# A change to a kernel

A Trainium2 kernel in raw Bass for eight cores. Each change is traced through the code before it is run; then its result is given, and at the end why.

## The inputs

From the reference program:

~~~python
kernel_name = 'mk_decoder_preln_d1_seqx_r4_973a48'
~~~

The reference program's inputs, by name, type and shape, before any split over the cores:

~~~text
x: float32 [8, 512, 256]
ctx_1024: float32 [8, 512, 256]
L0_attn_W_in: float32 [768, 256]
L0_attn_W_out: float32 [256, 256]
L0_attn_f_w1: float32 [2, 64, 1]
L0_attn_f_b1: float32 [2, 64]
L0_attn_f_w2: float32 [2, 256, 64]
L0_attn_f_b2: float32 [2, 256]
L0_xattn_ifgate_w: float32 [16, 768]
L0_xattn_ifgate_b: float32 [16]
L0_xattn_outnorm_w: float32 [256]
L0_ffn_W1: float32 [1024, 256]
L0_ffn_b1: float32 [1024]
L0_ffn_W2: float32 [256, 1024]
L0_ffn_b2: float32 [256]
~~~

## The kernel

This version passes the check below. Parts that the changes do not touch are left out, as marked.

~~~python
from contextlib import ExitStack
import numpy as np
from concourse import mybir
F32 = mybir.dt.float32
F32R = mybir.dt.float32r
BF16 = mybir.dt.bfloat16
ALU = mybir.AluOpType
ACT = mybir.ActivationFunctionType
AX_X = mybir.AxisListType.X
P = 128
CORES = 8
L, D = 512, 256
NT = L // P
KT = D // P
HALF = L // 2
ORDER, HID = 2, 64
NFFT = 2 * L
FJ = 4
WORKED = (1, 0, 2, 3)
MATS = 12
NS = 2 * FJ
FC = NS * P
LN_EPS = 1e-5
NH, DH = 8, 32
HT = P // DH
# ... lines 26 to 36 left out
ROUND = 1.5 * 2.0**23
# ... lines 38 to 42 left out
EXPONENT_MASKED = (2, 6, 7)
# ... lines 44 to 47 left out
SCORE_BANKS = (0, 1, 4, 5)
VECTOR_SCORES = (0, 1, 6, 7)
SCALAR_SCORES = (2, 3, 4, 5)
# ... lines 51 to 64 left out
def transform_tables():
# ... lines 66 to 73 left out
    fwd = np.stack([m[:, j * P:(j + 1) * P] for m, j in mats], axis=1)
    w = np.full(FJ * P, 2.0 / NFFT)
    w[0] = 1.0 / NFFT
    inv = np.stack([(m * w)[:, j * P:(j + 1) * P].T for m, j in mats], axis=1)
# ... lines 78 to 81 left out
    sums = np.concatenate([hc[:, :HALF], hs[:, HALF:], nyq, 0 * nyq], axis=1)
    hs[:, 0] = 0.0
    diffs = np.concatenate([hc[:, HALF:], hs[:, :HALF]], axis=1)
    tile = lambda a: a.reshape(HALF // P, P, -1).transpose(1, 0, 2)
    t = np.arange(L)
    full_s = np.sin(2 * np.pi / NFFT * np.outer(t, k)).sum(0)
    fsum = full_s[HALF:].reshape(2, P).T
    f = lambda a: np.ascontiguousarray(a, dtype=np.float32)
    return f(fwd), f(inv), f(tile(sums)), f(tile(diffs)), f(fsum)
# ... lines 91 to 114 stand in the diff
        self.eng, self.sem, self.n = eng, sem, 0
    def mark(self, ins):
        self.n += 1
        ins.then_inc(self.sem, 1)
    def then(self, ins):
        self.mark(ins)
        self.eng.wait_ge(self.sem, self.n)
def decoder_layer(nc, t_in, c_in, out):
    main = ExitStack()
    with main:
        def put(stack, name, shape, dt=F32):
            return stack.enter_context(nc.sbuf_tensor(name, shape, dt))
        def sb(name, shape, dt=F32):
            return put(main, name, shape, dt)
        def sem(name):
            return main.enter_context(nc.semaphore(name))
        bank = [main.enter_context(nc.psum_tensor(f"bank{i}", [P, 512], F32)) for i in range(8)]
        res = sb("res", [P, NT, D])
# ... lines 133 to 141 left out
        rounder = sb("rounder", [P, 1])
        ident = sb("ident", [P, P])
        identb = sb("identb", [P, P], BF16)
        ones = sb("ones", [P, P])
        awake = sb("awake", [P, L], BF16)
        onesrow = sb("onesrow", [NH, L])
# ... lines 148 to 159 left out
        w2q = sb("w2q", [P, FT * D], F32R)
        qsum = sb("qsum", [P, 2])
        qden = sb("qden", [P, 2])
# ... lines 163 to 172 stand in the diff
        heads = sb("heads", [P, GV])
        pa = ExitStack()
        fspec = put(pa, "fspec", [P, FC])
# ... lines 176 to 181 stand in the diff
        inv = put(pa, "inv", [P, MATS, P])
        xn_t = put(pa, "xn_t", [P, KT, L])
        xf = put(pa, "xf", [P, 2, KT, 2, P])
        xff = put(pa, "xff", [P, 2, KT, 2, P])
        vg = put(pa, "vg", [P, 2, 2, 2, D])
        vf2 = put(pa, "vf2", [P, 2, 2, D])
        g2 = put(pa, "g2", [P, KT, L])
        eo = put(pa, "eo", [P, 2, 2, D])
        minus = put(pa, "minus", [P, 2, D])
# ... lines 191 to 200 stand in the diff
        xn = put(pw, "xn", [P, NT, D])
        pw.close()
        gm = put(pa, "gm", [P, 4, 2, D])
        prod = put(pa, "prod", [P, 2, 4, D])
        spec = put(pa, "spec", [P, 2, 2, D])
        pa.close()
        pb = ExitStack()
        qn = put(pb, "qn", [P, NT, D])
        q_t = put(pb, "q_t", [P, KT, L])
# ... lines 210 to 239 left out
        x3h = put(pc, "x3h", [P, KT, L], F32R)
        x3l = put(pc, "x3l", [P, KT, L], F32R)
        ff = put(pc, "ff", [P, 4, HALF])
        ffh = put(pc, "ffh", [P, 4, HALF], F32R)
        ffl = put(pc, "ffl", [P, 4, HALF], F32R)
        pc.close()
        own_v, own_p = sem("own_v"), sem("own_p")
        s_ldx = [sem(f"s_ldx{i}") for i in range(2)]
        s_ldf, s_ldsum, s_lddif, s_ldw2, s_win, s_fwd, s_inv, s_wout = (sem(n) for n in (
# ... lines 249 to 255 stand in the diff
        s_midp, s_mid, s_fs, s_fsa, s_fsv, s_filt, s_filta = (sem(n) for n in (
            "s_midp", "s_mid", "s_fs", "s_fsa", "s_fsv", "s_filt", "s_filta"))
        s_var, s_rstd = sem("s_var"), sem("s_rstd")
        s_xn, s_tp, s_xt, s_xtv, s_xf = sem("s_xn"), sem("s_tp"), sem("s_xt"), sem("s_xtv"), sem("s_xf")
        s_vp, s_va, s_vv = sem("s_vp"), sem("s_va"), sem("s_vv")
        s_f, s_m, s_fu, s_specc, s_specs, s_first, s_b = (sem(n) for n in (
            "s_f", "s_m", "s_fu", "s_specc", "s_specs", "s_first", "s_b"))
        s_e1, s_e2 = sem("s_e1"), sem("s_e2")
        s_gm, s_gmp, s_vsum, s_v1 = sem("s_gm"), sem("s_gmp"), sem("s_vsum"), sem("s_v1")
        s_g2p, s_g2 = sem("s_g2p"), sem("s_g2")
        s_minus, s_eo, s_v2, s_v2p, s_op, s_res = (sem(n) for n in ("s_minus", "s_eo", "s_v2", "s_v2p", "s_op", "s_res"))
        s_gathered = sem("s_gathered")
        s_qs, s_qp, s_qr, s_qa, s_qc, s_quant = (sem(n) for n in ("s_qs", "s_qp", "s_qr", "s_qa", "s_qc", "s_quant"))
        s_qn, s_qtp, s_qt, s_qtv, s_gp, s_th = (sem(n) for n in ("s_qn", "s_qtp", "s_qt", "s_qtv", "s_gp", "s_th"))
        s_fabs, s_fexp, s_fln, s_gi, s_lsg, s_rowi, s_rowf = (sem(n) for n in (
            "s_fabs", "s_fexp", "s_fln", "s_gi", "s_lsg", "s_rowi", "s_rowf"))
        s_sc, s_sca, s_scv, s_scm, s_aw, s_awh, s_mx, s_ms, s_split, s_aw0 = (sem(n) for n in (
            "s_sc", "s_sca", "s_scv", "s_scm", "s_aw", "s_awh", "s_mx", "s_ms", "s_split", "s_aw0"))
        s_ek, s_ent, s_en, s_vs, s_st, s_bd, s_ip, s_in = (sem(n) for n in (
            "s_ek", "s_ent", "s_en", "s_vs", "s_st", "s_bd", "s_ip", "s_in"))
        s_dx, s_ed, s_pm, s_pmp, s_pv, s_num, s_numa, s_sq, s_ng = (sem(n) for n in (
            "s_dx", "s_ed", "s_pm", "s_pmp", "s_pv", "s_num", "s_numa", "s_sq", "s_ng"))
        s_rms, s_rln, s_rf, s_rb = sem("s_rms"), sem("s_rln"), sem("s_rf"), sem("s_rb")
        s_x3, s_xp, s_xh, s_xl, s_fp, s_fr, s_flp, s_fl, s_fo, s_ob = (sem(n) for n in (
# ... lines 280 to 286 left out
        def wait_scored(eng, h):
            if h in VECTOR_SCORES:
                eng.wait_ge(s_scv, VECTOR_SCORES.index(h) + 1)
            elif h in POOL_MASKED:
                eng.wait_ge(s_scm, POOL_MASKED.index(h) + 1)
            else:
                eng.wait_ge(s_sca, SCALAR_SCORES.index(h) + 1)
        def weighed(n):
            i, h = n // TWINS, 2 * (n % TWINS)
            two, hs = slice(i * HALF, (i + 1) * HALF), slice(h, h + 2)
# ... lines 297 to 312 stand in the diff
            sp.dma_start(w1n[:].rearrange("p (k n) -> p k n", k=KT),
                         t_in["w1_t"].rearrange("(k p) n -> p k n", p=P)).then_inc(s_w1, 16)
            sp.dma_start(w2n[:].rearrange("p (f n) -> p f n", f=FT),
                         t_in["w2_t"].rearrange("(f p) n -> p f n", p=P)).then_inc(s_w2, 16)
            sp.dma_start(wout[:], t_in["w_out_t"].rearrange("(k p) n -> p k n", p=P)).then_inc(s_wout, 16)
# ... lines 318 to 327 stand in the diff
            sp.dma_start(gain[:], t_in["norm_w"].partition_broadcast(P)).then_inc(s_late, 16)
            sp.dma_start(b2c[:], t_in["b2"].partition_broadcast(P)).then_inc(s_late, 16)
            sp.dma_start(b1c[:], t_in["b1"].rearrange("(f p) -> p f", p=P),
                         allow_slow_non_contiguous=True).then_inc(s_late, 16)
            for i, tiles in enumerate(RESULTS):
                sp.wait_ge(s_ob, i + 1)
                sp.dma_start(out.rearrange("(t p) d -> p t d", p=P)[:, tiles], ob[:, tiles]).then_inc(s_out, 16)
            sp.wait_ge(s_out, 16 * len(RESULTS))
        @block.gpsimd
        def _(pool):
            own = Own(pool, own_p)
            own.then(pool.memset(ident[:], 0.0))
# ... lines 340 to 346 stand in the diff
                pool.tensor_tensor(rstd[:, i, two], var[:, i, two], half[:, 0:len(range(NT)[two])], ALU.pow).then_inc(s_rstd, 1)
            def spectrum(g):
                pool.wait_ge(s_m, g + 1)
                if g >= 2:
                    pool.wait_ge(s_b, g - 1)
                m = prod[:, g % 2]
# ... lines 353 to 368 stand in the diff
            pool.tensor_tensor(gm[:, 2], eo[:, 0], vg[:, 1, 1], ALU.mult).then_inc(s_gmp, 1)
            pool.wait_ge(s_gmp, 1)
            pool.wait_ge(s_gm, 2)
            pool.tensor_tensor(eo[:, 0], gm[:, 0], gm[:, 1], ALU.add).then_inc(s_vsum, 1)
            pool.memset(cv[:, :, :, DH:V1], 1.0)
            for j in range(FJ):
                spectrum(FJ + j)
# ... lines 376 to 379 left out
            pool.tensor_tensor(v2[:, :, to], ypm[:, 1, :, n], g2[:, :, to], ALU.mult).then_inc(s_v2p, 1)
# ... lines 381 to 385 left out
            pool.tensor_scalar(gain1[:], gain[:], 1.0, None, ALU.add).then_inc(s_gain, 1)
            pool.wait_ge(s_gain, 1)
            def masked(h):
                pool.wait_ge(s_sca, SCALAR_SCORES.index(h) + 1)
                pool.tensor_tensor(sc[:, h].rearrange("p (c t) -> p c t", c=NT), sc[:, h].rearrange("p (c t) -> p c t", c=NT),
                                   causal[:].unsqueeze(1).to_broadcast([P, NT, P]), ALU.mult).then_inc(s_scm, 1)
# ... lines 392 to 395 left out
            pool.tensor_tensor(aw2[DH:DH + NH], aw[:].rearrange("h (i c s) -> h i c s", i=2, c=2)[:, :, 0],
                               aw2[0:NH].bitcast(F32), ALU.subtract).then_inc(s_aw0, 1)
# ... lines 398 to 401 left out
            pool.tensor_tensor(msum[:], lf[:], mx[:], ALU.add).then_inc(s_ms, 1)
            pool.wait_ge(s_en, 1)
            pool.wait_ge(s_ms, 1)
            def weighted(c):
                i0 = c * (c + 1) // 2
                w = en[:, i0:i0 + c + 1].unsqueeze(3).to_broadcast([P, c + 1, NH, V1])
                pool.tensor_tensor(vs[:, i0:i0 + c + 1], cv[:, 0:c + 1], w, ALU.mult).then_inc(s_vs, 1)
            def weigh_all(n0, n1):
                for n in range(n0, n1):
                    if n in POOL_DECAYS:
# ... lines 412 to 415 left out
                        pool.tensor_tensor(to, score, decay, ALU.mult).then_inc(s_pmp, 1)
# ... lines 417 to 420 left out
            pool.tensor_scalar(floor[:], en[:, PAIRS + NT - 1:NEN], DEN_EPS, None, ALU.add).then_inc(s_floor, 1)
            def gained(i):
# ... lines 423 to 426 left out
                pool.tensor_tensor(ng[:, two], num[:, two, :, 0:DH], gain1[:].rearrange("p (h e) -> p h e", h=NH).unsqueeze(1)
                                   .to_broadcast([P, 2, NH, DH]), ALU.mult).then_inc(s_ng, 1)
            def residual_bias(i):
                two = slice(2 * i, 2 * i + 2)
                pool.tensor_tensor(rb[:, two], res3[:, two], b2c[:].unsqueeze(1).to_broadcast([P, 2, D]), ALU.add).then_inc(s_rb, 1)
            gained(0)
            weigh_all(7, 8)
            inverse_root(5, 2, slice(0, 2))
# ... lines 435 to 437 left out
                pool.tensor_tensor(ffl[:, n % 4], ff[:, n % 4], ffh[:, n % 4].bitcast(F32), ALU.subtract).then_inc(s_flp, 1)
            inverse_root(6, 2, slice(2, 4))
            residual_bias(0)
# ... lines 441 to 454 stand in the diff
            act.wait_ge(s_mid, 1)
            sines = 3 * HALF
            plus, minus_ = midway[:, 0:1], midway[:, 1:2]
            act.activation(fspec[:, 0:P], bank[0][:, 0:P], ACT.Identity, bias=plus)
            act.activation(fspec[:, P:HALF], bank[0][:, P:HALF], ACT.Identity, bias=minus_)
            act.activation(fspec[:, sines:FC:2], bank[0][:, HALF:L:2], ACT.Identity, bias=plus)
            act.activation(fspec[:, sines + 1:FC:2], bank[0][:, HALF + 1:L:2], ACT.Identity, bias=minus_).then_inc(s_fsa, 1)
            act.wait_ge(s_tp, 1)
            act.activation(xn_t[:, 0], bank[3][:], ACT.Copy).then_inc(s_xt, 1)
            def filter_copy(i, n, banks):
                act.wait_ge(s_filt, n)
                for o, where in enumerate(banks):
                    act.activation(filt[:, o, 2 * i:2 * i + 2], bank[where][:].rearrange("p (n d) -> p n d", d=D),
                                   ACT.Copy).then_inc(s_filta, 1)
# ... lines 469 to 482 stand in the diff
            def second_differences(o):
                for pm in range(2):
                    act.wait_ge((s_b if pm else (s_e1, s_e2)[o]), (o + 1) * FJ if pm else 1)
                    if o == 0:
                        act.activation(minus[:, pm], bank[pm][:, D:2 * D], ACT.Copy).then_inc(s_minus, 1)
                    else:
                        act.activation(minus[:, pm].rearrange("p (k n) -> p k n", k=KT),
                                       bank[4 + pm][:].rearrange("p (k s n) -> p k s n", k=KT, s=2)[:, :, 1],
                                       ACT.Copy).then_inc(s_minus, 1)
            def first_slot(o):
# ... lines 493 to 496 left out
                act.activation(spec[0:1, n % 2], prod[0:1, n % 2, 0:2], ACT.Copy).then_inc(s_first, 1)
# ... lines 498 to 504 left out
            def scale_round(i, wn):
                act.wait_ge(s_qr, i + 1)
                act.activation(wn[:], wn[:], ACT.Copy, bias=ROUND, scale=qrec[:, i:i + 1]).then_inc(s_qa, 1)
            def take_off(i, wn, wq):
                act.wait_ge(s_qc, i + 1)
                act.activation(wq[:], wn[:], ACT.Identity, bias=rounder[:]).then_inc(s_quant, 1)
# ... lines 511 to 515 left out
            for i, t in enumerate(UNFOLDED):
                act.wait_ge(s_gathered, i + 1)
                act.activation(res2[:, t], bank[PROJECTED_BANKS[i]][:, 0:D], ACT.Copy).then_inc(s_res, 1)
            for i in range(2):
                act.wait_ge(s_qtp, 2 * i + 1)
                act.activation(q_t[:, 0, i * HALF:(i + 1) * HALF], bank[(6, 4)[i]][:, i * HALF:(i + 1) * HALF], ACT.Copy).then_inc(s_qt, 1)
# ... lines 522 to 527 left out
            act.activation(fln[:], fexp[:], ACT.Ln, bias=ones[:, 0:1]).then_inc(s_fln, 1)
            def scores(h):
                act.wait_ge(s_sc, h + 1)
                act.activation(sc[:, h], bank[SCORE_BANKS[h % HT]][:], ACT.Copy, scale=float(DH) ** -0.5).then_inc(s_sca, 1)
            scores(2)
            act.wait_ge(s_aw, 1)
            for c in range(2):
                act.activation(aw2[2 * DH * c:2 * DH * c + NH],
                               aw[:].rearrange("h (i c s) -> h i c s", i=2, c=2)[:, :, c], ACT.Copy).then_inc(s_awh, 1)
# ... lines 537 to 554 left out
            act.activation(en[:, 0:PAIRS], bank[2][:, 0:PAIRS * NH].rearrange("p (n r) -> p n r", r=NH), ACT.Copy).then_inc(s_en, 1)
# ... lines 556 to 569 left out
            act.activation(num[:, 0], bank[4][:, 0:HV].rearrange("p (h e) -> p h e", h=NH), ACT.Copy).then_inc(s_numa, 1)
            act.wait_ge(s_numa, 1)
            squares(0, slice(0, 1)).then_inc(s_sq, 1)
            act.wait_ge(s_ent, 2)
            act.activation(en[:, PAIRS:NEN], bank[2][:, PAIRS * NH:NEN * NH].rearrange("p (n r) -> p n r", r=NH),
                           ACT.Copy).then_inc(s_en, 1)
# ... lines 576 to 582 left out
            squares(1, slice(1, 2)).then_inc(s_sq, 1)
# ... lines 584 to 586 left out
            def upper(i):
                two = slice(i * HALF, (i + 1) * HALF)
                for k in range(KT):
                    act.wait_ge(s_xp, 2 * i + k + 1)
                    act.activation(x3h[:, k, two], bank[X3_BANKS[i][k]][:, two], ACT.Copy).then_inc(s_xh, 1)
# ... lines 592 to 594 left out
            squares(3, slice(3, 4)).then_inc(s_sq, 1)
            act.wait_ge(s_late, 64)
            for n in range(FF_STEPS):
# ... lines 598 to 603 left out
                act.activation(ffh[:, n % 4], bank[b][:, 0:HALF], ACT.Relu, bias=b1c[:, f:f + 1])
                if n == 1:
                    guess(1)
                act.activation(ff[:, n % 4], bank[b][:, 0:HALF], ACT.Relu, bias=b1c[:, f:f + 1]).then_inc(s_fr, 1)
        @block.tensor
        def _(pe):
            def stay_awake(n, where):
# ... lines 611 to 630 stand in the diff
                        rows = slice(o * HID, (o + 1) * HID)
# ... lines 632 to 658 stand in the diff
                g, j = o * FJ + n, WORKED[n]
                if g >= 2:
                    pe.wait_ge(s_fu, g - 1)
                for cs in (1, 0) if o else (0, 1):
# ... lines 663 to 665 left out
                    for i, u in enumerate(folds):
                        last = pe.matmul(bank[6 + g % 2][:, cs * D:(cs + 1) * D], fwd[:, matrix(j, cs) + i],
# ... lines 668 to 671 left out
            def backward1(n):
# ... lines 673 to 675 left out
                for cs in range(2) if j < FJ // 2 else (1, 0):
                    pe.wait_ge(s_specs if cs else s_specc, n + 1)
                    for i, u in enumerate(second_folds(j, cs)):
                        last = pe.matmul(bank[part(j, cs)][:, u * D:(u + 1) * D], inv[:, matrix(j, cs) + i],
                                         spec[:, n % 2, cs], start=(n == 0), stop=(n == FJ - 1),
                                         skip_group_check=True)
# ... lines 682 to 684 left out
            def backward2(n):
# ... lines 686 to 688 left out
                for cs in range(2) if j < FJ // 2 else (1, 0):
                    pe.wait_ge(s_specs if cs else s_specc, FJ + n + 1)
                    folds, m = second_folds(j, cs), matrix(j, cs)
                    for k in range(KT):
                        last = pe.matmul(bank[4 + part(j, cs)][:, k * HALF + folds[0] * P:k * HALF + (folds[-1] + 1) * P],
                                         spec[:, n % 2, cs, k * P:(k + 1) * P],
                                         inv[:, m:m + len(folds)].rearrange("p s a -> p (s a)"),
                                         start=(n == 0 and k == 0), stop=(n == FJ - 1), skip_group_check=True)
                    if n == FJ - 1 and part(j, cs) == 0:
# ... lines 698 to 701 left out
                    last = pe.matmul(bank[2 + k][:], win[:, c, 2 * D + k * P:2 * D + (k + 1) * P], xn_t[:, c],
                                     start=(c == 0), stop=(c == KT - 1))
                last.then_inc(s_g2p, 1)
# ... lines 705 to 727 stand in the diff
            def gates(q, c):
                src, w = (q_t, wg) if q else (k_t, wkv)
                for k in range(KT):
                    last = pe.matmul(bank[3][:, c * 2 * NH:(c + 1) * 2 * NH], src[:, k, c * P:(c + 1) * P], w[:, k],
                                     start=False, stop=(q and k == KT - 1),
                                     skip_group_check=True)
# ... lines 734 to 740 stand in the diff
            gates(False, 0)
            forward(1, 0)
            forward(1, 1)
# ... lines 744 to 754 left out
            pe.wait_ge(s_fu, 2 * FJ)
# ... lines 756 to 767 left out
            for i, t in enumerate(UNFOLDED):
                pe.wait_ge(s_qn, i + 1)
                for k in range(KT):
                    last = pe.transpose(bank[(6, 4)[t // 2] + k][:, t * P:(t + 1) * P], qn[:, t, k * P:(k + 1) * P], ident[:])
                    if i >= 2:
                        last.then_inc(s_qtp, 1)
            stay_awake(1, 2)
            for i in range(2):
                pe.wait_ge(s_qt, i + 1)
                pe.wait_ge(s_qtv, i + 1)
# ... lines 778 to 807 stand in the diff
                    pe.wait_ge(s_ed, n - 2)
                if n == 0:
                    pe.wait_ge(s_aw0, 1)
                    pe.wait_ge(s_split, 2)
                for e in range(2):
# ... lines 813 to 821 stand in the diff
                for n in range(n0, n1):
                    last = pe.transpose(bank[2][:, n * NH:(n + 1) * NH], ek[:, n], ident[0:NH, 0:NH])
                last.then_inc(s_ent, 1)
# ... lines 825 to 856 left out
            pe.wait_ge(s_cast, 32)
# ... lines 858 to 865 left out
            pe.wait_ge(s_sca, len(SCALAR_SCORES))
            pe.wait_ge(s_scv, len(VECTOR_SCORES))
# ... lines 868 to 932 left out
            for n in range(FF_STEPS - FF_AHEAD, FF_STEPS):
                project(n)
        @block.vector
        def _(dve):
            own = Own(dve, own_v)
            dve.memset(awake[:], 0.0).then_inc(s_awake, 1)
# ... lines 939 to 949 stand in the diff
                    last = dve.bn_aggr(mv[:, i, t], stats[:, i, t])
                own.mark(last)
            def variances(i, tiles):
                dve.tensor_scalar(var[:, i, tiles], mv[:, i, tiles, 1], LN_EPS, None, ALU.add).then_inc(s_var, 1)
            def token_stats(i, src, tiles):
                for t in range(tiles.start, tiles.stop):
                    last = dve.bn_stats(stats[:, i, t], src[:, t])
                own.mark(last)
                aggregate(i, tiles)
                dve.wait_ge(own_v, own.n)
                variances(i, tiles)
            def normalise(n, i, src, dst, done, two):
                dve.wait_ge(s_rstd, n)
# ... lines 963 to 971 stand in the diff
            for i in range(2):
                dve.wait_ge(s_ldx[i], 16)
# ... lines 974 to 981 stand in the diff
            dve.wait_ge(s_xt, 1)
            for pm, op in enumerate((ALU.add, ALU.subtract)):
                dve.tensor_tensor(xf[:, pm, :, 0], xn_t[:, :, 0:P], xn_t[:, :, L - 1:L - 1 - P:-1], op)
                dve.tensor_tensor(xf[:, pm, :, 1], xn_t[:, :, HALF - 1:P - 1:-1], xn_t[:, :, HALF:HALF + P], op).then_inc(s_xf, 1)
# ... lines 986 to 1009 stand in the diff
                dve.wait_ge(s_f, g + 1)
                if g >= 2:
                    dve.wait_ge(s_specc, g - 1)
                if o == 0 and n == 0:
                    dve.wait_ge(s_filta, 2 * ORDER)
                if o == 0 and j == 0:
                    dve.wait_ge(s_fixed, 1)
                if o == 0 and n == FJ // 2:
                    dve.wait_ge(s_biased, 2 * ORDER)
# ... lines 1019 to 1023 left out
                dve.tensor_tensor(m[:, 0:2], both, filt[:, o, j:j + FJ + 1:FJ], ALU.mult).then_inc(s_m, 1)
                dve.tensor_tensor(m[:, 2], xs, filt[:, o, j], ALU.mult)
                dve.tensor_tensor(m[:, 3], xc, filt[:, o, FJ + j], ALU.mult).then_inc(s_fu, 1)
# ... lines 1027 to 1029 left out
                dve.tensor_tensor(spec[:, g % 2, 1], m[:, 2], m[:, 3], ALU.add).then_inc(s_specs, 1)
# ... lines 1031 to 1034 left out
            def clip(i, wn):
                dve.wait_ge(s_qa, i + 1)
                dve.tensor_scalar(wn[:], wn[:], ROUND + 1.0, ROUND - 1.0, ALU.min, ALU.max).then_inc(s_qc, 1)
# ... lines 1038 to 1040 left out
            def unfold_tokens(pm):
                dve.wait_ge(s_minus, pm + 1)
                unfold(bank[pm][:, 0:D], minus[:, pm], eo[:, pm, 0], eo[:, pm, 1])
            def unfold_channels(pm, far):
                n = slice(HALF - 1, P - 1, -1) if far else slice(0, P)
                dve.tensor_tensor(eo[:, pm, :, n], bank[4 + pm][:].rearrange("p (k s n) -> p k s n", k=KT, s=2)[:, :, 0],
                                  minus[:, pm].rearrange("p (k n) -> p k n", k=KT),
                                  ALU.subtract if far else ALU.add).then_inc(s_eo, 1)
            def joined(t):
                n = conv_tokens(t)
                own.mark(dve.tensor_tensor(ypm[:, t // 2, :, n], eo[:, 0, :, n], eo[:, 1, :, n], ALU.add if t < 2 else ALU.subtract))
            def gated(t):
                n, to = conv_tokens(t), gated_tokens(t)
                dve.tensor_tensor(v2[:, :, to], ypm[:, t // 2, :, n], g2[:, :, to], ALU.mult).then_inc(s_v2, 1)
# ... lines 1055 to 1067 stand in the diff
            own.then(dve.tensor_tensor(gm[:, 3], eo[:, 1], vg[:, 0, 1], ALU.mult))
            dve.wait_ge(s_gmp, 1)
            own.then(dve.tensor_tensor(eo[:, 1], gm[:, 2], gm[:, 3], ALU.add))
# ... lines 1071 to 1088 left out
            dve.wait_ge(own_v, own.n)
# ... lines 1090 to 1094 left out
            dve.wait_ge(own_v, own.n - 1)
            gated(0)
            dve.wait_ge(own_v, own.n)
# ... lines 1098 to 1107 left out
            dve.wait_ge(own_v, own.n)
# ... lines 1109 to 1112 left out
            dve.wait_ge(own_v, own.n)
# ... lines 1114 to 1117 left out
            for i in range(2):
                dve.wait_ge(s_qtp, 2 * i + 2)
                dve.tensor_copy(q_t[:, 1, i * HALF:(i + 1) * HALF], bank[(7, 5)[i]][:, i * HALF:(i + 1) * HALF]).then_inc(s_qtv, 1)
            clip(1, w2n)
            def scores(h):
                dve.wait_ge(s_sc, h + 1)
                dve.scalar_tensor_tensor(sc[:, h].rearrange("p (c t) -> p c t", c=NT),
                                         bank[SCORE_BANKS[h % HT]][:].rearrange("p (c t) -> p c t", c=NT), float(DH) ** -0.5,
                                         causal[:].unsqueeze(1).to_broadcast([P, NT, P]), ALU.mult, ALU.mult).then_inc(s_scv, 1)
# ... lines 1127 to 1262 left out
def kernel(x, ctx_1024, L0_attn_W_in, L0_attn_W_out, L0_attn_f_w1, L0_attn_f_b1, L0_attn_f_w2, L0_attn_f_b2,
# ... lines 1264 to 1270 left out
    f_w2b = np.stack([np.concatenate([w2[0], b2[0], rest]), np.concatenate([b2[1], rest, w2[1]])])
# ... lines 1272 to 1279 left out
    dram = lambda name, a, kind="ExternalInput": nc.dram_tensor(name, a.shape, mybir.dt.from_np(a.dtype), kind=kind).ap()
    t_in = {n: dram(f"in_{n}_dram", a) for n, a in per_core[0].items()}
    c_in = {n: dram(f"table_{n}_dram", a) for n, a in consts.items()}
# ... lines 1283 to 1288 left out
~~~

## The check

Each version is built for the chip and then run in the instruction-level simulator with its race detector on. The run must end, and the outputs must be finite and agree with the reference within bounds. A version can fail by a data race, a semaphore race, a deadlock, NaN or inf, wrong values, a read of memory that it has not written, or a refusal by the build. The simulator fills memory that was never written with NaN and refuses most reads of bytes that still belong to an earlier tile. The race detector takes semaphore waits and drains, with what follows from them, as order. Queue order serves between TensorE's matmuls and transposes, except in the row-tile case below; on another engine it does not order a compute instruction's write after an earlier compute instruction's read, whatever the distance. It also counts as data races, when nothing orders them, two engines on one PSUM bank and 32-partition quadrant, reads included; two matmuls from different row tiles of one tiling mode into one bank and quadrant; and two Pool instructions in which different Q7 cores both read or both write the same 16 partitions, the cores being counted from each operand's start partition. A wait on an engine's compute instruction covers its earlier compute instructions. Most reads of SBUF or PSUM bytes last written under another tensor's name are refused, padding included.

## Change 1, to the kernel above

~~~diff
--- before.py
+++ after.py
@@ -91,24 +91,20 @@
 def tables():
     fwd, inv, sums, diffs, fsum = transform_tables()
     line = np.linspace(0.0, 1.0, L, dtype=np.float32)
-    time = np.zeros((P, 11), np.float32)
+    moments = np.ones((2, FJ, P), np.float32)
     for i in range(2):
         m = np.arange(i * P, (i + 1) * P)
-        time[:, 2 * i] = line[m]
-        time[:, 2 * i + 1] = line[np.minimum(L - m, L - 1)]
-    time[:, 4] = line[HALF]
-    time[1:, 5], time[1:, 6] = 1.0, -1.0
-    time[0, 7:11] = 1.0, -1.0, 1.0, 0.0
+        moments[0, 2 * i], moments[0, 2 * i + 1] = line[m], line[np.where(m, L - m, HALF)]
     s, t = np.arange(P)[:, None], np.arange(P)[None, :]
     mask = np.tile(np.where(s <= t, 0.0, NEG), (1, 2)).astype(np.float32)
     causal = (s <= t).astype(np.float32)
     head = np.arange(P)[:, None] // DH == np.arange(GV)[None, :] // V1
     heads = (head / np.sqrt(DH)).astype(np.float32)
-    pick = np.zeros((P, NH, 2, P), np.float32)
+    pick = np.zeros((P, NH, 2), np.float32)
     for h in range(NH):
         for c in range(2):
             pick[2 * DH * c + h, h, c], pick[2 * DH * c + DH + h, h, c] = 1.0, 1.0
-    return {"fwd": fwd, "inv": inv, "sums": sums, "diffs": diffs, "fsum": fsum, "time": time,
+    return {"fwd": fwd, "inv": inv, "sums": sums, "diffs": diffs, "fsum": fsum, "moments": moments,
             "mask": mask, "causal": causal, "heads": heads, "pick": pick}
 class Own:
     def __init__(self, eng, sem):
@@ -163,10 +159,9 @@
         qrec = sb("qrec", [P, 2])
         ctx = sb("ctx", [P, NT, D])
         k_t = sb("k_t", [P, KT, L])
-        k_z = sb("k_z", [P, HT, KT, L])
         cv = sb("cv", [P, NT, NH, V1])
         mx2 = sb("mx2", [P, L], F32R)
-        pick = sb("pick", [P, NH, 2, P], F32R)
+        pick = sb("pick", [P, NH, 2], F32R)
         aw2 = sb("aw2", [P, 2, P], F32R)
         mask = sb("mask", [P, HALF], BF16)
         causal = sb("causal", [P, P])
@@ -176,6 +171,7 @@
         fw2 = put(pa, "fw2", [P, D])
         fb2 = put(pa, "fb2", [P, ORDER, D])
         fb0 = put(pa, "fb0", [1, ORDER, D])
+        fbrow = put(pa, "fbrow", [1, ORDER, D])
         fsum = put(pa, "fsum", [P, 2])
         filt = put(pa, "filt", [P, ORDER, NS, D])
         fwd = put(pa, "fwd", [P, MATS, P])
@@ -191,10 +187,11 @@
         ypm = vf2
         v2 = put(pa, "v2", [P, KT, L])
         pw = ExitStack()
-        time = put(pw, "time", [P, 11])
+        sign = put(pw, "sign", [P, 6])
+        moments = put(pw, "moments", [2, FJ, P])
         midway = put(pw, "midway", [P, 2])
-        fwb = put(pw, "fwb", [P, 2, P])
-        feat = put(pw, "feat", [P, 5, P])
+        fwb = put(pw, "fwb", [2, P])
+        feat = put(pw, "feat", [P, FJ, P])
         fold = put(pw, "fold", [P, 2, 2, P])
         sums = put(pw, "sums", [P, 2, L + 2])
         diffs = put(pw, "diffs", [P, 2, L])
@@ -249,7 +246,7 @@
             "s_ldf", "s_ldsum", "s_lddif", "s_ldw2", "s_win", "s_fwd", "s_inv", "s_wout"))
         s_ctx, s_keys, s_gate, s_w1, s_w2, s_late, s_causal, s_cast, s_out = (sem(n) for n in (
             "s_ctx", "s_keys", "s_gate", "s_w1", "s_w2", "s_late", "s_causal", "s_cast", "s_out"))
-        s_awake, s_ident, s_kzero = (sem(n) for n in ("s_awake", "s_ident", "s_kzero"))
+        s_awake, s_ident, s_sign, s_fbp, s_fb2 = (sem(n) for n in ("s_awake", "s_ident", "s_sign", "s_fbp", "s_fb2"))
         s_ldb2, s_ldfs, s_fb0, s_fixed, s_biased = (sem(n) for n in ("s_ldb2", "s_ldfs", "s_fb0", "s_fixed", "s_biased"))
         s_wkv, s_gain, s_floor = sem("s_wkv"), sem("s_gain"), sem("s_floor")
         s_feat, s_silu, s_fold = sem("s_feat"), sem("s_silu"), sem("s_fold")
@@ -297,16 +294,10 @@
             return pmat[:, hs, two], sc[:, hs, two], edec[:, hs]
         @block.sync
         def _(sp):
-            sp.dma_start(fwb[:].rearrange("p a n -> p (a n)"), t_in["f_wb"].partition_broadcast(P)).then_inc(s_ldf, 16)
-            sp.dma_start(time[:], c_in["time"]).then_inc(s_ldf, 16)
+            x = t_in["x"].rearrange("(i t p) d -> i p t d", i=2, p=P)
+            sp.dma_start(res[:, 0:2], x[0]).then_inc(s_ldx[0], 16)
             sp.dma_start(sums[:], c_in["sums"]).then_inc(s_ldsum, 16)
-            x = t_in["x"].rearrange("(i t p) d -> i p t d", i=2, p=P)
-            for i in range(2):
-                sp.dma_start(res[:, 2 * i:2 * i + 2], x[i]).then_inc(s_ldx[i], 16)
             sp.dma_start(diffs[:], c_in["diffs"]).then_inc(s_lddif, 16)
-            for o in range(ORDER):
-                rows = slice(o * HID, (o + 1) * HID)
-                sp.dma_start(fw2[rows], t_in["f_w2b"][o, rows]).then_inc(s_ldw2, 16)
             sp.dma_start(win[:], t_in["w_in_t"].rearrange("(k p) n -> p k n", p=P)).then_inc(s_win, 16)
             sp.dma_start(fwd[:], c_in["fwd"]).then_inc(s_fwd, 16)
             sp.dma_start(inv[:], c_in["inv"]).then_inc(s_inv, 16)
@@ -318,10 +309,6 @@
             sp.dma_start(wg[:], t_in["gate_t"].rearrange("(k p) n -> p k n", p=P)).then_inc(s_gate, 16)
             sp.dma_start(gb[:], t_in["gate_b"].unsqueeze(0)).then_inc(s_gate, 16)
             sp.dma_start(k_t[:], t_in["ctx_t"].rearrange("(k p) t -> p k t", p=P)).then_inc(s_keys, 16)
-            sp.wait_ge(s_kzero, 1)
-            for j in range(HT):
-                rows = slice(j * DH, (j + 1) * DH)
-                sp.dma_start(k_z[rows, j], t_in["ctx_t"].rearrange("(k p) t -> p k t", p=P)[rows]).then_inc(s_keys, 16)
             sp.dma_start(ctx[:], t_in["ctx"].rearrange("(t p) d -> p t d", p=P)).then_inc(s_ctx, 16)
             sp.dma_start(causal[:], c_in["causal"]).then_inc(s_causal, 16)
             sp.dma_start(heads[:], c_in["heads"]).then_inc(s_late, 16)
@@ -340,7 +327,14 @@
             pool.affine_select(out=ident[:], in_=ident[:], compare_op=ALU.not_equal, fill=1.0, base=0,
                                pattern=[[-1, P]], channel_multiplier=1).then_inc(s_ident, 1)
             own.then(pool.memset(half[:], -0.5))
-            pool.memset(rounder[:], -ROUND)
+            own.then(pool.memset(sign[:], 0.0))
+            for n, value in enumerate((1.0, -1.0)):
+                own.then(pool.memset(sign[:, n:n + 1], value))
+            own.then(pool.memset(sign[0:1, 0:2], 0.0))
+            for n, value in enumerate((1.0, -1.0, 1.0)):
+                own.mark(pool.memset(sign[0:1, 2 + n:3 + n], value))
+            pool.wait_ge(own_p, own.n)
+            pool.memset(rounder[:], -ROUND).then_inc(s_sign, 1)
             pool.memset(ones[:], 1.0)
             def inverse_root(n, i, two):
                 pool.wait_ge(s_var, n)
@@ -353,16 +347,15 @@
                 pool.tensor_tensor(spec[:, g % 2, 0], m[:, 0], m[:, 1], ALU.subtract).then_inc(s_specc, 1)
             inverse_root(1, 0, slice(0, 2))
             inverse_root(2, 0, slice(2, 4))
-            pool.memset(k_z[:], 0.0).then_inc(s_kzero, 1)
-            pool.dma_start(pick[:], c_in["pick"]).then_inc(s_cast, 16)
-            pool.dma_start(mask[:], c_in["mask"]).then_inc(s_cast, 16)
-            pool.wait_ge(s_ldb2, 32)
+            pool.wait_ge(s_fb2, 1)
             pool.tensor_scalar(fb0[:], fb2[0:1], float(L), None, ALU.mult).then_inc(s_fb0, 1)
             pool.wait_ge(s_fb0, 1)
             pool.wait_ge(s_filta, ORDER)
             pool.tensor_tensor(filt[0:1, :, 0], filt[0:1, :, 0], fb0[:], ALU.add).then_inc(s_fixed, 1)
             for j in range(FJ):
                 spectrum(j)
+            pool.dma_start(pick[:], c_in["pick"]).then_inc(s_cast, 16)
+            pool.dma_start(mask[:], c_in["mask"]).then_inc(s_cast, 16)
             pool.wait_ge(s_gate, 32)
             pool.tensor_tensor(wkv[:], wg[:, KT:2 * KT], wg[:, 2 * KT:3 * KT], ALU.add).then_inc(s_wkv, 1)
             pool.wait_ge(s_gm, 1)
@@ -441,14 +434,21 @@
             residual_bias(1)
         @block.scalar
         def _(act):
+            act.dma_start(fwb[:], t_in["f_wb"].rearrange("(a n) -> a n", a=2)).then_inc(s_ldf, 16)
+            act.dma_start(moments[:], c_in["moments"]).then_inc(s_ldf, 16)
+            act.dma_start(res[:, 2:4], t_in["x"].rearrange("(i t p) d -> i p t d", i=2, p=P)[1]).then_inc(s_ldx[1], 16)
+            act.dma_start(fbrow[:], t_in["f_w2b"].rearrange("o (g r) d -> (o g) r d", r=HID)[1:3, 0].unsqueeze(0)).then_inc(s_ldb2, 16)
             for o in range(ORDER):
-                act.dma_start(fb2[:, o], t_in["f_w2b"][o, HID - o * HID].partition_broadcast(P)).then_inc(s_ldb2, 16)
+                rows = slice(o * HID, (o + 1) * HID)
+                act.dma_start(fw2[rows], t_in["f_w2b"][o, rows]).then_inc(s_ldw2, 16)
             act.dma_start(fsum[:], c_in["fsum"]).then_inc(s_ldfs, 16)
             act.preload_act_table_set("silu_and_others")
-            act.wait_ge(s_feat, 1)
-            act.activation(feat[:, 0:2], feat[:, 0:2], ACT.Silu).then_inc(s_silu, 1)
-            act.wait_ge(s_feat, 2)
-            act.activation(feat[:, 2:5], feat[:, 2:5], ACT.Silu).then_inc(s_silu, 1)
+            for i in range(2):
+                act.wait_ge(s_feat, i + 1)
+                act.activation(feat[:, 2 * i:2 * i + 2], bank[1 + 4 * i][:, 0:HALF].rearrange("p (a n) -> p a n", a=2),
+                               ACT.Silu).then_inc(s_silu, 1)
+            act.wait_ge(s_fbp, 1)
+            act.activation(fb2[:], bank[6][:].rearrange("p (o d) -> p o d", o=ORDER), ACT.Copy).then_inc(s_fb2, 1)
             act.wait_ge(s_midp, 1)
             act.activation(midway[:], bank[2][:, 0:2], ACT.Copy).then_inc(s_mid, 1)
             act.wait_ge(s_fs, 1)
@@ -469,14 +469,17 @@
             def magnitudes(i, wn):
                 act.wait_ge((s_w1, s_w2)[i], 16)
                 act.activation((ob, rb)[i][:].rearrange("p t d -> p (t d)").bitcast(BF16), wn[:], ACT.Abs, accum_out=qsum[:, i:i + 1]).then_inc(s_qs, 1)
-            def values_gate(i, where):
-                act.wait_ge(s_vp, i + 1)
-                act.activation(vg[:, i // 2, 1], bank[where][:].rearrange("p (a d) -> p a d", a=2),
-                               ACT.Copy).then_inc(s_va, 1)
+            def values_copy(pm):
+                act.wait_ge(s_vp, pm + 1)
+                act.activation(vg[:, pm, 0], bank[1 + 2 * pm][:].rearrange("p (a d) -> p a d", a=2), ACT.Copy).then_inc(s_va, 1)
+            def values_gate(pm):
+                act.wait_ge(s_vp, 3 + pm)
+                act.activation(vg[:, pm, 1], bank[4 + pm][:].rearrange("p (a d) -> p a d", a=2), ACT.Copy).then_inc(s_va, 1)
             filter_copy(0, 1, (5, 6))
-            values_gate(0, 0)
-            values_gate(2, 2)
-            filter_copy(2, 2, (4, 5))
+            values_copy(1)
+            filter_copy(2, 3, (4, 5))
+            values_gate(0)
+            values_gate(1)
             def gate_copy(k):
                 act.wait_ge(s_g2p, k + 1)
                 act.activation(g2[:, k], bank[2 + k][:], ACT.Copy).then_inc(s_g2, 1)
@@ -611,20 +614,36 @@
                 for _ in range(n):
                     pe.matmul(bank[where][:], awake[:, 0:P], awake[:], start=True, stop=True)
             pe.wait_ge(s_awake, 1)
-            stay_awake(10, 7)
+            stay_awake(8, 7)
+            pe.wait_ge(s_ldf, 32)
+            for i in range(FJ):
+                last = pe.matmul(bank[1 + 4 * (i // 2)][:, (i % 2) * P:(i % 2 + 1) * P], moments[:, i], fwb[:], start=True, stop=True)
+                if i % 2:
+                    last.then_inc(s_feat, 1)
+            pe.wait_ge(s_ldb2, 16)
+            pe.matmul(bank[6][:], onesrow[0:1, 0:P], fbrow[:].rearrange("p o d -> p (o d)"), start=True, stop=True).then_inc(s_fbp, 1)
+            stay_awake(4, 7)
             pe.wait_ge(s_ldsum, 16)
+            pe.wait_ge(s_sign, 1)
             for i in range(2):
                 pe.wait_ge(s_fold, i + 1)
                 last = pe.matmul(bank[0][:], fold[:, 0, i], sums[:, i, 0:L], start=(i == 0), stop=(i == 1))
             last.then_inc(s_fs, 1)
-            pe.matmul(bank[2][:, 0:2], feat[:, 4], time[:, 7:9], start=True, stop=True).then_inc(s_midp, 1)
+            pe.matmul(bank[2][:, 0:2], feat[:, 1], sign[:, 2:4], start=True, stop=True).then_inc(s_midp, 1)
+            pe.wait_ge(s_ident, 1)
+            for t in range(NT):
+                pe.wait_ge(s_xn, t + 1)
+                for k in range(KT):
+                    last = pe.transpose(bank[3 + k][:, t * P:(t + 1) * P], xn[:, t, k * P:(k + 1) * P], ident[:])
+                    if t == NT - 1:
+                        last.then_inc(s_tp, 1)
             pe.wait_ge(s_lddif, 16)
             for i in range(2):
                 pe.matmul(bank[1][:], fold[:, 1, i], diffs[:, i], start=(i == 0), stop=False, skip_group_check=True)
             nyquist = bank[1][:, HALF:HALF + 2]
             for i in range(2):
                 pe.matmul(nyquist, fold[:, 0, i], sums[:, i, L:L + 2], start=False, stop=False, skip_group_check=True)
-            pe.matmul(nyquist, feat[:, 4], time[:, 9:11], start=False, stop=True, skip_group_check=True).then_inc(s_fs, 1)
+            pe.matmul(nyquist, feat[:, 1], sign[:, 4:6], start=False, stop=True, skip_group_check=True).then_inc(s_fs, 1)
             def filters(i, banks):
                 for n in range(2 * i, 2 * i + 2):
                     for o, where in enumerate(banks):
@@ -632,27 +651,23 @@
                         last = pe.matmul(bank[where][:, (n % 2) * D:(n % 2 + 1) * D], fspec[rows, n * P:(n + 1) * P], fw2[rows],
                                          start=True, stop=True, tile_position=(rows.start, 0))
                 last.then_inc(s_filt, 1)
-            pe.wait_ge(s_ident, 1)
-            for t in range(NT):
-                pe.wait_ge(s_xn, t + 1)
-                for k in range(KT):
-                    last = pe.transpose(bank[3 + k][:, t * P:(t + 1) * P], xn[:, t, k * P:(k + 1) * P], ident[:])
-                    if t == NT - 1:
-                        last.then_inc(s_tp, 1)
+            pe.wait_ge(s_fb2, 1)
             pe.wait_ge(s_fsa, 1)
             pe.wait_ge(s_ldw2, 32)
             filters(0, (5, 6))
-            pe.wait_ge(s_win, 16)
-            for i in range(4):
-                pm, gate = i // 2, i % 2 == 0
-                pe.wait_ge(s_xf, i + 1)
-                if i == 1:
-                    pe.wait_ge(s_fsv, 1)
+            filters(3, (2, 7))
+            def projected(pm, gate, where):
+                pe.wait_ge(s_xf, 2 * pm + (1 if gate else 2))
                 for u in range(2):
                     for k in range(KT):
-                        last = pe.matmul(bank[i][:, u * D:(u + 1) * D], (xf if gate else xff)[:, pm, k, u],
+                        last = pe.matmul(bank[where][:, u * D:(u + 1) * D], (xf if gate else xff)[:, pm, k, u],
                                          win[:, k, D:2 * D] if gate else win[:, k, 0:D], start=(k == 0), stop=(k == KT - 1))
                 last.then_inc(s_vp, 1)
+            pe.wait_ge(s_win, 16)
+            pe.wait_ge(s_fsv, 1)
+            pe.wait_ge(s_xt, 1)
+            for pm in range(2):
+                projected(pm, False, 1 + 2 * pm)
             pe.wait_ge(s_filta, 1)
             filters(2, (4, 5))
             def forward(o, n):
@@ -705,23 +720,26 @@
             def magnitude(i, where):
                 pe.wait_ge(s_qs, i + 1)
                 pe.matmul(bank[where][:, 0:2], ones[:], qsum[:, i:i + 1].to_broadcast([P, 2]), start=True, stop=True).then_inc(s_qp, 1)
-            pe.wait_ge(s_va, 2)
-            pe.wait_ge(s_vv, 2)
+            pe.wait_ge(s_va, 1)
+            pe.wait_ge(s_vv, 1)
             pe.wait_ge(s_filta, 2)
             pe.wait_ge(s_fwd, 16)
             forward(0, 0)
+            pe.wait_ge(s_biased, ORDER)
             forward(0, 1)
             filters(1, (2, 3))
             pe.wait_ge(s_filta, 4)
-            filters(3, (4, 5))
+            projected(0, True, 4)
             pe.wait_ge(s_inv, 16)
             backward1(0)
             forward(0, 2)
+            projected(1, True, 5)
             backward1(1)
             forward(0, 3)
             backward1(2)
             backward1(3)
             pe.wait_ge(s_biased, 2 * ORDER)
+            pe.wait_ge(s_va, 3)
             gate2(0)
             gate2(1)
             magnitude(0, 4)
@@ -734,7 +752,7 @@
                 return last
             pe.wait_ge(s_g2, KT)
             pe.wait_ge(s_wkv, 1)
-            pe.wait_ge(s_keys, 16 * (1 + HT))
+            pe.wait_ge(s_keys, 16)
             pe.wait_ge(s_gate, 32)
             pe.matmul(bank[3][:, 0:NT * 2 * NH], onesrow[0:1, 0:P], gb[0:1].unsqueeze(1).to_broadcast([1, NT, 2 * NH]),
                       start=True, stop=False, skip_group_check=True)
@@ -778,30 +796,33 @@
                 for c in range(2 * i, 2 * i + 2):
                     last = gates(True, c)
             last.then_inc(s_gp, 1)
-            def scores(h):
-                if h - HT in VECTOR_SCORES:
-                    pe.wait_ge(s_scv, VECTOR_SCORES.index(h - HT) + 1)
-                elif h >= HT:
-                    pe.wait_ge(s_sca, SCALAR_SCORES.index(h - HT) + 1)
+            def scores(*pair):
+                for h in pair:
+                    if h - HT in VECTOR_SCORES:
+                        pe.wait_ge(s_scv, VECTOR_SCORES.index(h - HT) + 1)
+                    elif h >= HT:
+                        pe.wait_ge(s_sca, SCALAR_SCORES.index(h - HT) + 1)
                 for c in range(NT):
                     t = slice(c * P, (c + 1) * P)
-                    last = pe.matmul(bank[SCORE_BANKS[h % HT]][:, t], k_z[:, h % HT, h // HT, t], q_t[:, h // HT, t],
-                                     start=True, stop=True)
-                last.then_inc(s_sc, 1)
+                    for h in pair:
+                        rows, k = slice(h % HT * DH, (h % HT + 1) * DH), h // HT
+                        last = pe.matmul(bank[SCORE_BANKS[h % HT]][:, t], k_t[rows, k, t], q_t[rows, k, t], start=True, stop=True,
+                                         tile_position=(rows.start, 0))
+                        if c == NT - 1:
+                            last.then_inc(s_sc, 1)
             def rows(src, where):
                 for c in range(NT):
                     last = pe.transpose(bank[where][0:NH, c * P:(c + 1) * P], src[:, c], ident[:])
                 return last
             pe.wait_ge(s_res, NT)
-            for h in range(2):
-                scores(h)
+            scores(0, 1)
             pe.wait_ge(s_gi, 1)
             rows(gi, 6).then_inc(s_rowi, 1)
-            scores(2)
+            scores(2, 3)
             pe.wait_ge(s_lsg, 1)
             rows(lsg, 2).then_inc(s_rowf, 1)
-            for h in range(3, NH):
-                scores(h)
+            scores(4, 5)
+            scores(6, 7)
             def decay(n):
                 i = n // TWINS
                 if n >= 3:
@@ -813,9 +834,9 @@
                     h, out_ = 2 * (n % TWINS) + e, bank[DECAY_BANKS[n]][:, e * HALF:(e + 1) * HALF]
                     if n in EXPONENT_MASKED:
                         pe.matmul(out_, identb[:], mask[:], start=True, stop=False, skip_group_check=True)
-                    pe.matmul(out_, aw2[:, i], pick[:, h].rearrange("p c s -> p (c s)"), start=n not in EXPONENT_MASKED, stop=False,
+                    pe.matmul(out_, aw2[:, i], pick[:, h].unsqueeze(2).to_broadcast([P, 2, P]), start=n not in EXPONENT_MASKED, stop=False,
                               skip_group_check=True)
-                    last = pe.matmul(out_, pick[:, h, 0], mx2[:, i * HALF:(i + 1) * HALF], start=False, stop=True,
+                    last = pe.matmul(out_, pick[:, h, 0:1].to_broadcast([P, P]), mx2[:, i * HALF:(i + 1) * HALF], start=False, stop=True,
                                      skip_group_check=True)
                 last.then_inc(s_dx, 1)
             def remainders(n0, n1):
@@ -939,11 +960,6 @@
             dve.memset(onesrow[:], 1.0)
             dve.memset(aw2[:].bitcast(F32), 0.0)
             own.then(dve.memset(mx2[:].bitcast(F32), 0.0))
-            dve.wait_ge(s_ldf, 32)
-            for i in range(5):
-                last = dve.scalar_tensor_tensor(feat[:, i], fwb[:, 0], time[:, i:i + 1], fwb[:, 1], ALU.mult, ALU.add)
-                if i in (1, 4):
-                    last.then_inc(s_feat, 1)
             def aggregate(i, tiles):
                 dve.wait_ge(own_v, own.n)
                 for t in range(NT)[tiles]:
@@ -963,9 +979,10 @@
                 for t in range(NT)[two]:
                     dve.tensor_scalar(dst[:, t], src[:, t], mv[:, i, t, 0:1], rstd[:, i, t:t + 1],
                                       ALU.subtract, ALU.mult).then_inc(done, 1)
+            dve.wait_ge(s_sign, 1)
             dve.wait_ge(s_silu, 1)
-            dve.scalar_tensor_tensor(fold[:, 0, 0], feat[:, 1], time[:, 5:6], feat[:, 0], ALU.mult, ALU.add)
-            dve.scalar_tensor_tensor(fold[:, 1, 0], feat[:, 1], time[:, 6:7], feat[:, 0], ALU.mult, ALU.add).then_inc(s_fold, 1)
+            dve.scalar_tensor_tensor(fold[:, 0, 0], feat[:, 1], sign[:, 0:1], feat[:, 0], ALU.mult, ALU.add)
+            dve.scalar_tensor_tensor(fold[:, 1, 0], feat[:, 1], sign[:, 1:2], feat[:, 0], ALU.mult, ALU.add).then_inc(s_fold, 1)
             dve.wait_ge(s_silu, 2)
             dve.tensor_tensor(fold[:, 0, 1], feat[:, 2], feat[:, 3], ALU.add)
             dve.tensor_tensor(fold[:, 1, 1], feat[:, 2], feat[:, 3], ALU.subtract).then_inc(s_fold, 1)
@@ -974,8 +991,6 @@
                 token_stats(0, res, slice(2 * i, 2 * i + 2))
             for i in range(2):
                 normalise(1 + i, 0, res, xn, s_xn, slice(2 * i, 2 * i + 2))
-            dve.wait_ge(s_fs, 2)
-            dve.tensor_copy(fspec[:, HALF:3 * HALF], bank[1][:]).then_inc(s_fsv, 1)
             dve.wait_ge(s_tp, 2)
             dve.tensor_copy(xn_t[:, 1], bank[4][:]).then_inc(s_xtv, 1)
             dve.wait_ge(s_xtv, 1)
@@ -986,24 +1001,22 @@
                 dve.wait_ge(s_xf, 2 * pm + 1)
                 dve.tensor_tensor(xff[:, pm, :, 0], xf[:, pm, :, 0], xf[:, pm, :, 1], ALU.add)
                 dve.tensor_tensor(xff[:, pm, :, 1], xf[:, pm, :, 0], xf[:, pm, :, 1], ALU.subtract).then_inc(s_xf, 1)
-            def values_copy(i):
-                dve.wait_ge(s_vp, i + 1)
-                dve.tensor_copy(vg[:, i // 2, 0], bank[i][:].rearrange("p (a d) -> p a d", a=2)).then_inc(s_vv, 1)
-            values_copy(1)
-            values_copy(3)
+                if pm == 0:
+                    dve.wait_ge(s_fs, 2)
+                    dve.tensor_copy(fspec[:, HALF:3 * HALF], bank[1][:]).then_inc(s_fsv, 1)
             def biased_cosines():
-                dve.wait_ge(s_ldb2, 16 * ORDER)
-                dve.wait_ge(s_filt, 3)
+                dve.wait_ge(s_filt, 4)
                 for o in range(ORDER):
                     dve.tensor_tensor(filt[:, o, 2:4], bank[2 + o][:].rearrange("p (n d) -> p n d", d=D),
                                       fb2[:, o:o + 1].to_broadcast([P, 2, D]), ALU.add).then_inc(s_biased, 1)
             def biased_sines():
                 dve.wait_ge(s_ldfs, 16)
-                dve.wait_ge(s_filt, 4)
+                dve.wait_ge(s_fb2, 1)
+                dve.wait_ge(s_filt, 2)
                 for o in range(ORDER):
                     for n in range(2):
                         last = dve.scalar_tensor_tensor(filt[:, o, FJ + 2 + n], fb2[:, o], fsum[:, n:n + 1],
-                                                        bank[4 + o][:, n * D:(n + 1) * D], ALU.mult, ALU.add)
+                                                        bank[2 + 5 * o][:, n * D:(n + 1) * D], ALU.mult, ALU.add)
                     last.then_inc(s_biased, 1)
             def products(o, n):
                 g, j = o * FJ + n, WORKED[n]
@@ -1055,13 +1068,16 @@
             def fold_again(pm):
                 dve.tensor_tensor(vf2[:, pm, 0], eo[:, pm, 0], eo[:, pm, 1], ALU.add)
                 dve.tensor_tensor(vf2[:, pm, 1], eo[:, pm, 0], eo[:, pm, 1], ALU.subtract).then_inc(s_v1, 1)
+            biased_sines()
+            dve.wait_ge(s_vp, 1)
+            dve.tensor_copy(vg[:, 0, 0], bank[1][:].rearrange("p (a d) -> p a d", a=2)).then_inc(s_vv, 1)
             products(0, 0)
+            biased_cosines()
             products(0, 1)
-            biased_cosines()
-            biased_sines()
             products(0, 2)
             products(0, 3)
             unfold_tokens(0)
+            dve.wait_ge(s_va, 1 + ORDER)
             dve.tensor_tensor(gm[:, 0], eo[:, 0], vg[:, 0, 1], ALU.mult).then_inc(s_gm, 1)
             unfold_tokens(1)
             dve.tensor_tensor(gm[:, 1], eo[:, 1], vg[:, 1, 1], ALU.mult).then_inc(s_gm, 1)
~~~

### Trace

1. Hunks in order.
- Tables: `time` becomes `moments` [2, 4, 128]; `pick` shrinks to [128, 8, 2].
- Buffers: `k_z` goes, `pick` shrinks, `fbrow` joins pa; pw gets `sign`, `moments`, and smaller `fwb` and `feat`.
- Semaphores: `s_kzero` goes; `s_sign`, `s_fbp`, `s_fb2` come.
- SP: filter loads, the second half of x and the `k_z` loads leave.
- Pool: `sign` memsets, `s_fb2` wait, later `pick` and `mask` loads.
- ACT: issues the moved loads; Silu reads banks 1 and 5; copies `fb2` from bank 6; `values_copy`, `values_gate`.
- PE: matmuls for `feat` and `fbrow`, earlier transposes, new `filters` and `projected` order, paired row-tiled scores, broadcast `pick`.
- DVE: `feat` arithmetic goes, `fspec` copy moves, `biased_sines` comes first and reads banks 2 and 7.

2. Are the features the same? `moments[:, i]` [2,128] against `fwb` [2,128] gives line[p]*w[n] + 1*b[n]. For i=0 the pair is line[0..127] and line[512-m], with m=0 replaced by line[256]. The old fifth feature was line[256] everywhere, but only partition 0 of it was used. `sign[0, 2:6]` = 1, -1, 1, 0 matches the old columns 7 to 10, and columns 0 and 1 are ±1 with row 0 zero, matching `time[:, 5:7]`. The values agree.

3. Who orders `sign`? The full memset uses `own.then`, each column memset waits, the row memset waits, three disjoint marks follow, then `pool.wait_ge(own_p, own.n)`. `memset(rounder)` increments `s_sign`; PE and DVE both wait for it. All operands start at partition 0, so the same Q7 core owns row 0 each time.

4. `fbrow`: "o (g r) d -> (o g) r d" with r=64 gives groups (0,0), (0,1), (1,0), (1,1). `[1:3, 0]` picks row 64 of o=0 and row 0 of o=1, where b2[0] and b2[1] lie in `f_w2b`. The destination [1,2,256] matches, and `s_ldb2` 16 covers the DMA.

5. The stationary operand of the new matmul is `onesrow[0:1, 0:P]`. Who writes it before this read? DVE begins with `dve.memset(awake[:], 0.0).then_inc(s_awake, 1)`, then `dve.memset(onesrow[:], 1.0)`, then `aw2`, then `own.then(... mx2 ...)`. The `s_awake` increment belongs to the instruction before the `onesrow` memset; it covers earlier instructions, not that later one. PE's waits up to the matmul are `s_awake` 1, `s_ldf` 32 and `s_ldb2` 16. The last two count ACT-issued DMAs from DRAM that wait on nothing from DVE. `own_v` is not waited on by PE here.

6. Could another path supply the order? The eight `stay_awake` matmuls take time but give no order. `s_feat` is now incremented by PE itself. `s_ldf` loads `fwb` and `moments`, whose issue on ACT has no DVE wait in front. The first PE wait that depends on later DVE work is `s_fold`, which comes after the `fbrow` matmul. So the DVE write of `onesrow` and the PE read are unordered on every schedule. By likely timing the memset finishes first, since the DMAs have roughly 2 µs of fixed cost by the Trainium skill's DMA page, so the bytes would hold 1.0 and not NaN. The detector still has an unordered write and read.

7. Bank reuse at the start. Bank 1 (Silu) is rewritten by `diffs` after `s_fold` 2, which follows `s_silu` 2. Banks 5 and 6 are rewritten by `filters(0)` after `s_fb2` and `s_fsa`, both later on ACT than the Silu reads. Bank 2 holds the midway product, read before `s_fsa`, then `filters(3, (2, 7))`. These are ordered.

8. Filter counts. PE order is filters 0, 3, 2, 1, so `s_filt` is 1, 2, 3, 4. ACT waits 1 and 3; `biased_sines` waits 2 and reads banks 2 and 7; `biased_cosines` waits 4 and reads 2 and 3. `forward(0, 1)` into bank 7 and `filters(1, (2, 3))` follow `s_biased` 2, and bank 3 was released by `s_va` 1. `filters(2, (4, 5))` follows `s_xf` 4 (the bank 4 copy is earlier on DVE) and `s_filta` 1 (bank 5 read). In each call o=0 keeps row tile 0 in one bank and o=1 row tile 64 in the other.

9. `s_vp`: values 1 and 2 in banks 1 and 3, gates 3 and 4 in banks 4 and 5. The gates follow `s_filta` 4, after the filter reads of 4 and 5. `forward(0, 0)` needs both value halves: `s_vv` 1 and `s_va` 1. `magnitude(0, 4)` follows `s_va` 3, and DVE waits `1 + ORDER` = 3 before the gate product. Nothing collides.

10. Is there a cycle? DVE waits `s_fs` 2 after pm=0; PE reaches it after transposes that need `s_xn`, issued earlier on DVE. DVE then waits `s_filt` 2, needing `s_fb2` and `s_fsa`, both reached by ACT. `forward(0, 1)` waits for `biased_sines`, which precedes DVE's wait for `s_f`. `biased_cosines` waits for `filters(1)`, which follows only forward 0 and 1. It runs through.

11. Scores: pair (0,1) uses rows 0..31 and 32..63 and banks 0 and 1; (2,3) uses banks 4 and 5. The same row tile always meets the same bank, h - 4 is waited for, and K=32 at partition 32j suits `tile_position`. Head h now reads `k_t[rows, k]` in place of a zero-padded key, the same sum. `s_keys` 16 matches one DMA.

12. `pick` broadcast: moving [P,2,P] and stationary [P,P] with step 0 repeat what the old table stored. The Trainium skill does not say that a zero step is barred in a stationary fp32r operand. Space drops by 16 KiB for `k_z` and about 8 KiB for `pick`, against 2 KiB for `fbrow`. The pw buffers that `prod` overlays were read before `s_fs` 2 and `s_filta` 4, which DVE waits for.

13. Weighing: values, banks and counts hold up in the printed lines. The one fault is the early read of `onesrow` by PE, certain on every schedule because `s_awake` is raised one instruction too early for it and no other wait reaches it. The forecast is a data race on `onesrow` between the DVE memset and the `fbrow` matmul; a NaN from unwritten bytes is much less likely, given the DMA delay.

Verdict before the run: it fails with a data race (chance of passing: 5 in 100).

### Result

The version failed with a data race.

~~~text
RaceCondition: Single-core race (core 0)
READ(onesrow) without proper synchronization with prior op WRITE(onesrow) which is DVE instruction #2, but this READ is only synchronized with DVE instructions through #1.
Prior Instruction I-1052 : DVE Memset out=[dt.float32@onesrow_set:[[512, 8], [1, 512]]] mode=Const constant=1065353216 
Current Instruction I-435 :  PE Matmult wait:S[s_ldb2]>=16 out=[dt.float32@bank6_set:[[512, 128], [1, 512]]] in=[dt.float32@fbrow_set:[[512, 1], [1, 512]], dt.float32@onesrow_set:[[512, 1], [1, 128]]] start_tensor_calc=True stop_tensor_calc=True tile_size=(32, 128) tile_position=(0, 0)  update:S[s_fbp]++1
~~~

## Trying a fix

Step 5 found it. The message's WRITE is DVE instruction #2, the `onesrow` memset; the READ is PE's `fbrow` matmul, ordered only through #1, the `awake` memset that raises `s_awake`. Raising `s_awake` on #2 instead covers both memsets and keeps its count at 1.

~~~diff
--- before.py
+++ after.py
@@ -957,6 +957,6 @@
         def _(dve):
             own = Own(dve, own_v)
-            dve.memset(awake[:], 0.0).then_inc(s_awake, 1)
-            dve.memset(onesrow[:], 1.0)
+            dve.memset(awake[:], 0.0)
+            dve.memset(onesrow[:], 1.0).then_inc(s_awake, 1)
             dve.memset(aw2[:].bitcast(F32), 0.0)
             own.then(dve.memset(mx2[:].bitcast(F32), 0.0))
~~~

PE's first wait, `s_awake` 1, now follows the `onesrow` memset, and a wait on that DVE instruction also covers the earlier `awake` memset. No count, buffer or bank moves, and the memset waits on nothing, so no cycle arises. The remaining risk is a second fault behind the first: the zero-step `pick` operands, the row-tiled scores, or a reused buffer in lines left out. The printed orders hold, so a pass is likely. Chance of passing: 82 in 100.

The patched version passed the check.

The pass confirms that raising `s_awake` one memset later orders `onesrow` before PE reads it, and that the build and simulator find no second fault; it was not run on a chip. The patch cures the fault at a count of 1. It gives up one overlap: the eight `stay_awake` matmuls, which read only `awake`, can no longer start during the `onesrow` memset. Another mend is to leave `s_awake` on the `awake` memset, raise a further count on the `onesrow` memset, and have PE wait for that count just before the `fbrow` matmul; it would keep the overlap.

## Why change 1 failed

A semaphore wait on a compute instruction covers the instruction that raises it and the earlier compute instructions on that engine, never a later one, and neither elapsed time nor DMA counts that wait on nothing from DVE can stand in for it.

Before the change the first printed read of `onesrow` on PE was the gate bias matmul into bank 3. It stood behind waits such as `s_fold`, which DVE raises after all its opening memsets, so `s_awake` never had to cover more than `awake`.

On a chip the missing order is real: the Trainium skill's overview calls unsynchronised access to the same memory a hazard. The warm-up matmuls and the DMA cost make the memset likely to finish first (not run), so harm is unclear.

The trace in hindsight. Steps 5 and 6 decided it, and both hold: the raising memset is one too early, and the first PE wait on later DVE work is `s_fold`. Recounting step 12 per partition gives 16 KiB for `k_z`, 8192 bytes down to 64 for `pick`, and 2 KiB for `fbrow`. The timing remark in step 6 was an estimate. Step 12 left the zero-step stationary operand open and took the `prod` overlay without adding addresses; step 9 did not see the left-out lines of `forward`. The patched version keeps all of this and passed, which settles these doubts for the build and simulator, not for the chip. The trace named no second fault.

To carry over. When a change moves the first read of a constant buffer towards the start of another engine's stream, find the instruction that raises the semaphore waited for and check that it is the buffer's writer or, where the writer is a compute instruction, a later compute instruction or drain on that engine, not the memset just before it. A chain of waits through another engine serves as well, if it starts at the writer or at such a later instruction.
